# A change to a kernel

A Trainium2 kernel in raw Bass. Each change is traced through the code before it is run; then its result is given, and at the end why.

## The inputs

From the reference program:

~~~python
kernel_name = 'mk_prb_d1_jaxref_r4_55c6e7'
~~~

The reference program's inputs, by name, type and shape:

~~~text
L0_attn_hidden_states: float32 [4, 2048, 256]
L0_attn_Wq: float32 [256, 256]
L0_attn_Wk: float32 [256, 256]
L0_attn_Wv: float32 [256, 256]
L0_attn_conv_q: float32 [256, 4]
L0_attn_conv_k: float32 [256, 4]
L0_attn_conv_v: float32 [256, 4]
L0_attn_W_init: float32 [1, 16, 16, 16]
L0_attn_ln_gamma: float32 [16]
L0_attn_ln_beta: float32 [16]
L0_attn_Wg: float32 [256, 256]
L0_attn_Wo: float32 [256, 256]
L0_ffn_Wr: float32 [256, 16]
L0_ffn_br: float32 [16]
L0_ffn_W1: float32 [16, 256, 256]
L0_ffn_b1: float32 [16, 256]
L0_ffn_g1: float32 [16, 256]
L0_ffn_be1: float32 [16, 256]
L0_ffn_W2: float32 [16, 256, 256]
L0_ffn_b2: float32 [16, 256]
~~~

## The kernel

This version passes the check below. Parts that the changes do not touch are left out, as marked.

~~~python
from contextlib import ExitStack
import concourse.bass as bass
from concourse import mybir
F32 = mybir.dt.float32
F16 = mybir.dt.float16
I32 = mybir.dt.int32
ALU = mybir.AluOpType
ACT = mybir.ActivationFunctionType
X = mybir.AxisListType.X
P = 128
B, L, D = 4, 2048, 256
H, DK = 16, 16
NCH = L // P
W = B * P
NT = B * NCH
E, HID = 16, 256
SCALE_W = 64.0
UNSCALE = 1.0 / SCALE_W
EPS = 1e-5
EPS_NORM = 1e-12
SLOT_TILES = 144
GRP = 4
ZROWS = SLOT_TILES // NCH
# ... lines 24 to 30 stand in the diff
        self.sem, self.per = sem, per
    def at(self, i, k):
        return i * self.per + k
    def wait(self, eng, i, k):
        eng.wait_ge(self.sem, i * self.per + k)
    def wait_before(self, eng, i, back, k):
        if isinstance(i, int):
            if i - back < 0:
                return
        eng.wait_ge(self.sem, (i - back) * self.per + k if isinstance(i, int) else i * self.per + (k - back * self.per))
class Landed:
    def __init__(self, sems):
        self.sems = sems
    def sem(self, i):
        return self.sems[i % len(self.sems)]
    def wait(self, eng, i):
        eng.wait_ge(self.sem(i), 16 * (i // len(self.sems) + 1))
    def wait_before(self, eng, i, back):
        if i >= back:
            self.wait(eng, i - back)
    def wait_all(self, eng, count):
        for n, s in enumerate(self.sems):
# ... lines 53 to 57 left out
class Chain:
    def __init__(self, eng, sem, step, passed=None):
        self.eng, self.sem, self.step, self.i, self.n, self.passed = eng, sem, step, 0, 0, passed
# ... lines 61 to 65 left out
    def wait(self, next_apart=False):
        self.eng.wait_ge(self.sem, self.i * self.step + self.n)
        if next_apart:
            apart(self.eng, self.passed)
    def link(self, ins):
        self.count(ins)
# ... lines 72 to 85 stand in the diff
    xsort = nc.dram_tensor("xsort", (SLOT_TILES * P, 2 * D), F16, kind="Internal").ap()
    ctx = ExitStack()
    with ctx:
        def sb(name, shape, dt=F32, c=ctx):
            return c.enter_context(nc.sbuf_tensor(name, shape, dt))
        def sem(name, c=ctx):
            return c.enter_context(nc.semaphore(name))
        ident = sb("ident", [P, P])
# ... lines 94 to 96 left out
        attention(nc, a, sb, sem, ident, logits, xsort, xrows)
        mid = ExitStack()
        with mid:
# ... lines 100 to 106 left out
            experts(nc, a, sb, sem, ident, xsort, *kept)
        combine(nc, a, sb, sem, wts, slots)
def attention(nc, a, sb_, sem_, ident, logits, xsort, xrows):
    ctx = ExitStack()
    with ctx:
        def sb(name, shape, dt=F32):
            return sb_(name, shape, dt, ctx)
        def sem(name):
            return sem_(name, ctx)
        def sig(name, per):
            return Signal(sem(name), per)
        wh = sb("wh", [P, 4, 2, D], F16)
        wl = sb("wl", [P, 4, 2, D], F16)
        wo = sb("wo", [P, 2, D])
        rh = sb("rh", [P, 2, E], F16)
        rl = sb("rl", [P, 2, E], F16)
        taps = sb("taps", [P, 6, 4])
        gam = sb("gam", [P, 1])
        bet = sb("bet", [P, 1])
        br = sb("br", [P, E])
# ... lines 127 to 134 stand in the diff
        blank = sb("blank", [P, 2 * D], F16)
        raw = sb("raw", [P, B * 2, 32])
        sm = [sb(f"sm{n}", [P, B * 2, 32]) for n in range(2)]
        xs = [sb(f"xs{n}", [P, B, D]) for n in range(2)]
        stats = sb("stats", [P, B, 6])
        mv = sb("mv", [P, B, 2])
        var = sb("var", [P, B])
# ... lines 142 to 145 left out
        xT = [sb(f"xT{n}", [P, 4, W], F16) for n in range(3)]
        pre = sb("pre", [P, 6, B, P + 3])
        acc = [sb(f"acc{n}", [P, 2, W]) for n in range(2)]
        qt = [sb(f"qt{n}", [P, 2, W]) for n in range(2)]
        kt = sb("kt", [P, 2, W])
# ... lines 151 to 157 stand in the diff
        epsq = [sb(f"epsq{n}", [P, B * H]) for n in range(3)]
        ta = sb("ta", [P, B * H])
        tt = sb("tt", [P, B * H])
        ga = sb("ga", [P, B * H], I32)
        rk = sb("rk", [P, B * H])
        gate = [sb(f"gate{n}", [P, 2, W]) for n in range(3)]
        sc = [sb(f"sc{n}", [P, 4, 3, 64]) for n in range(2)]
        oc = [sb(f"oc{n}", [P, 2, W]) for n in range(2)]
        osq = sb("osq", [P, 2, W])
        tb = sb("tb", [P, B * H])
# ... lines 168 to 175 stand in the diff
        banks = [ctx.enter_context(nc.psum_tensor(f"bank{n}", [P, W], F32)) for n in range(3)]
# ... lines 177 to 183 stand in the diff
            @block.sync
            def _(sp):
                for dst, src in ((ident[:], a["ident"]), (taps[:], a["taps"]), (gam[:], a["gam"]), (bet[:], a["bet"]), (br[:], a["br"]),
                                 (causal[:], a["cmask"][:, 0:64]), (bdmask[:], a["bdmask"]), (parity[:], a["parity"]), (wo[:], a["wat"][4])):
                    sp.dma_start(dst, src).then_inc(loaded, 16)
                for r in range(4):
                    rows = slice(32 * r, 32 * r + 32)
                    sp.dma_start(raw[rows, :, :].rearrange("p (b h) c -> p b h c", h=2), a["winit"][rows, :, :, rows]).then_inc(loaded, 16)
# ... lines 192 to 196 left out
                sp.wait_ge(loaded, 13 * 16)
            @block.scalar
            def _(act):
                for m in range(4):
                    act.wait_ge(loaded_w[m % 2], 16 * (m // 2 + 1))
                    act.activation(wh[:, m, :, :].rearrange("p h n -> p (h n)"), wf[m % 2][:, 0, :], ACT.Copy,
                                   scale=SCALE_W).then_inc(split_h, 1)
                act.wait_ge(loaded_r, 16)
                act.activation(rh[:].rearrange("p h n -> p (h n)"), wr32[:, 0, 0:2 * E], ACT.Copy, scale=SCALE_W).then_inc(split_h, 1)
# ... lines 206 to 212 stand in the diff
                    v.scalar_tensor_tensor(out=wl[:, m, :, :].rearrange("p h n -> p (h n)"), in0=wf[m % 2][:, 0, :],
                                           scalar=SCALE_W, in1=wh[:, m, :, :].rearrange("p h n -> p (h n)"),
                                           op0=ALU.mult, op1=ALU.subtract).then_inc(split_l, 1)
                dve.wait_ge(split_h, 5)
                dve.wait_ge(loaded_r, 16)
                v.scalar_tensor_tensor(out=rl[:].rearrange("p h n -> p (h n)"), in0=wr32[:, 0, 0:2 * E], scalar=SCALE_W,
                                       in1=rh[:].rearrange("p h n -> p (h n)"), op0=ALU.mult, op1=ALU.subtract).then_inc(split_l, 1)
# ... lines 220 to 235 stand in the diff
            def _(pool):
# ... lines 237 to 243 stand in the diff
        xt_in = landed("xt_in", 3)
        s_var, s_root, s_nb, s_xn, s_xh, s_xl = (sig("var_ok", 1), sig("root_ok", 1), sig("nb_ok", 1), sig("xn_ok", 4),
                                                 sig("xh_ok", 1), sig("xl_ok", 1))
        s_lg, s_lge = sig("logit_mm", 1), sig("logit_ok", 1)
        s_proj, s_p, s_tap, s_g = sig("proj_mm", 8), sig("pre_ok", 6), sig("tap_ok", 6), sig("gate_ok", 2)
        s_conv, s_hist, s_silu = sig("conv_ok", 6), sig("hist_ok", 1), sig("silu_ok", 3)
        s_qsq, s_ksq, s_km, s_sum, s_epsq, s_ta, s_rk = (sig("qsq_ok", 1), sig("ksq_ok", 1), sig("km_ok", 4), sig("sum_mm", 1),
                                                        sig("epsq_ok", 1), sig("ta_ok", 1), sig("rk_chain", 11))
        s_kT, s_kn, s_vT, s_vp, s_vbd = sig("kT_mm", 2), sig("kn_ok", 2), sig("vT_mm", 2), sig("vp_ok", 2), sig("vbd_ok", 4)
# ... lines 253 to 286 stand in the diff
        def wait_bank(eng, name, i):
            n = turn[name, i]
            if n >= 3:
                before, j = users[n - 3]
                signal, k = freed[before]
                signal.wait(eng, j, k)
                if before[0] == "p":
                    s_p.wait(eng, j, k)
        xt_order = sequence([(9, "route", 2), (A - 6, "att", 1)])
        xt_turn = {at: n for n, at in enumerate(xt_order)}
# ... lines 297 to 300 left out
        block = ctx.enter_context(nc.Block())
        @block.sync
        def _(sp):
            def load(j):
# ... lines 305 to 310 left out
            def load_columns(use):
                def f(i):
                    n = xt_turn[use, i]
                    xr_out.wait(sp, i)
                    if n >= 3:
                        used, j = xt_order[n - 3]
                        (s_lg if used == "route" else s_proj).wait(sp, j, 1 if used == "route" else 8)
                    sp.dma_start_transpose(xT[n % 3][:], xrows[i]).then_inc(xt_in.sem(n), 16)
                return f
            def store_at(i):
                s_at.wait(sp, i, 2)
                sp.dma_start(a["attn_rows"][:, i * P:(i + 1) * P, :].rearrange("b t c -> t b c"), at[:]).then_inc(at_out.sem(i), 16)
            def blank_slots(i):
# ... lines 324 to 330 stand in the diff
        @block.vector
        def _(dve):
            v = nc.vector
            c_n, c_conv, c_k, c_o = Chain(dve, chain_n, 8), Chain(dve, chain_conv, 12), Chain(dve, s_rk.sem, 11), Chain(dve, s_ro.sem, 11)
            def moments(j):
# ... lines 336 to 346 left out
                v.tensor_scalar(var[:], mv[:, :, 1], EPS, None, ALU.add).then_inc(s_var.sem, 1)
# ... lines 348 to 357 left out
            def conv(pair):
                def f(i):
                    c_conv.start(i, 4 * pair)
                    c = acc[pair % 2]
                    for j in range(3):
                        if j:
                            c_conv.wait()
                        for o in range(2):
# ... lines 366 to 370 left out
                            ins = v.scalar_tensor_tensor(out=y, in0=pre[:, blk, :, j:j + P], scalar=taps[:, blk, j:j + 1],
                                                         in1=y, op0=ALU.mult, op1=ALU.add)
# ... lines 373 to 378 left out
                        s_conv.wait(dve, i, 6)
                        v.tensor_copy(pre[:, :, :, 0:3].rearrange("p k b t -> p (k b) t"),
                                      pre[:, :, :, P:P + 3].rearrange("p k b t -> p (k b) t")).then_inc(s_hist.sem, 1)
# ... lines 382 to 397 stand in the diff
                inverse_sqrt(nc, c_k, rk[:], ta[:], tt[:], ga[:])
                c_k.end()
            def values(i):
                for n in range(2):
# ... lines 402 to 405 left out
                    v.tensor_tensor(vp[:, 2 * n:2 * n + 2, :].rearrange("p b (h k) -> p (b h) k", k=DK),
                                    bank(f"vT{n}", i)[:].rearrange("p (h k) -> p h k", k=DK),
                                    rk[:, 2 * n * H:(2 * n + 2) * H][:, :, None].to_broadcast([P, 2 * H, DK]),
                                    ALU.mult).then_inc(s_vp.sem, 1)
            def mask_scores(t):
                def f(i):
                    s_s.wait(dve, i, t + 1)
                    s_cross.wait(dve, i, t + 1)
                    if t < 2:
                        s_o.wait_before(dve, i, 1, 7 + t)
                    else:
                        s_o.wait(dve, i, t - 1)
                    v.tensor_tensor(sc[t % 2][:, :, 0:3:2, :], sbank[:, :, 0:192].rearrange("p r (k s) -> p r k s", s=64)[:, :, 0:3:2, :],
                                    causal[:, None, None, :].to_broadcast([P, 4, 2, 64]), ALU.mult).then_inc(s_sc.sem, 1)
                return f
            def accumulate(i):
                s_u.wait(dve, i, 1)
# ... lines 423 to 434 stand in the diff
                    s_R.wait(dve, i, o + 1)
                    s_wo.wait_before(dve, i, 1, 2)
                    v.scalar_tensor_tensor(out=og[:, o, :], in0=oc[i % 2][:, o, :], scalar=gam[:], in1=bank(f"R{o}", i)[:],
                                           op0=ALU.mult, op1=ALU.mult).then_inc(s_t.sem, 1)
                for o in range(2):
                    s_t.wait(dve, i, o + 1)
                    v.scalar_tensor_tensor(out=og[:, o, :], in0=og[:, o, :], scalar=bet[:], in1=gate[i % 3][:, o, :],
                                           op0=ALU.add, op1=ALU.mult).then_inc(s_og.sem, 1)
            work = {"moments": moments, "bias": bias, "logit": logit, "km": key_masks, "rk": key_norm, "v": values,
                    "raw": accumulate, "ro": out_norm, "og": scale}
            work.update({f"c{n}": conv(n) for n in range(3)})
# ... lines 446 to 453 stand in the diff
            def high(j):
                s_xn.wait(act, j, 4)
                xr_out.wait_before(act, j, 2)
                act.activation(xhl[j % 2][:, :, 0, :], xn[:], ACT.Copy).then_inc(s_xh.sem, 1)
            def evac(blk):
                def f(i):
                    s_proj.wait(act, i, blk + 1)
                    s_hist.wait_before(act, i, 1, 1)
                    src = bank(f"p{blk}", i)[:].rearrange("p (b t) -> p b t", b=B)
                    act.activation(pre[:, blk, :, 3:], src, ACT.Copy, scale=UNSCALE).then_inc(s_p.sem, 1)
                    if blk < 2:
                        s_silu.wait_before(act, i, 1, 3)
                    elif blk >= 4:
                        s_silu.wait(act, i, 1)
                    act.activation(acc[blk // 2 % 2][:, blk % 2, :].rearrange("p (b t) -> p b t", b=B), src, ACT.Copy,
# ... lines 469 to 471 left out
                def f(i):
                    s_proj.wait(act, i, 7 + h)
                    s_og.wait_before(act, i, 3, 2)
                    act.activation(gate[i % 3][:, h, :], bank(f"g{h}", i)[:], ACT.Copy, scale=UNSCALE).then_inc(s_g.sem, 1)
                return f
            def silu(pair):
                def f(i):
                    s_conv.wait(act, i, 2 * pair + 2)
                    if pair == 0:
                        s_o.wait_before(act, i, 2, 8)
                    if pair == 1:
                        s_kT.wait_before(act, i, 1, 2)
                        s_km.wait_before(act, i, 1, 4)
                    if pair == 2:
                        s_vT.wait_before(act, i, 1, 2)
                    act.activation((qt[i % 2], kt, vt)[pair][:], acc[pair % 2][:], ACT.Silu).then_inc(s_silu.sem, 1)
                return f
            def query_squares(i):
# ... lines 490 to 492 left out
            def key_squares(i):
# ... lines 494 to 497 left out
                def f(i):
                    s_kT.wait(act, i, n + 1)
                    s_u.wait_before(act, i, 1, 1)
                    act.activation(kn[:, 2 * n:2 * n + 2, :].rearrange("p b c -> p (b c)"), bank(f"kT{n}", i)[:], ACT.Copy).then_inc(s_kn.sem, 1)
                return f
            def spread(i):
                s_vp.wait(act, i, 2)
                s_o.wait_before(act, i, 1, 8)
                for s in range(2):
                    for e in range(2):
                        src = vp[64 * s:64 * s + 64, :, :].rearrange("p b (k e v) -> p (b k) e v", e=2, v=DK)[:, :, e, :]
                        dst = vbd[64 * e:64 * e + 64, :, s, :, 16 * e:16 * e + 16]
                        act.activation(dst, src.rearrange("p (b k) v -> p b k v", b=B), ACT.Copy).then_inc(s_vbd.sem, 1)
            def cross(t):
                def f(i):
                    s_s.wait(act, i, t + 1)
                    if t < 2:
                        s_o.wait_before(act, i, 1, 7 + t)
                    else:
                        s_o.wait(act, i, t - 1)
                    act.activation(sc[t % 2][:, :, 1, :], sbank[:, :, 64:128], ACT.Copy).then_inc(s_cross.sem, 1)
                return f
            def out(b):
                def f(i):
                    s_o.wait(act, i, 2 * b + 2)
                    src = obank[:, 0:256].rearrange("p (h t) -> p h t", h=2)
                    if b == 0:
                        s_t.wait_before(act, i, 2, 2)
                        s_vm.wait_before(act, i, 1, 1)
# ... lines 527 to 553 stand in the diff
            def root(j):
                s_var.wait(pool, j, 1)
                s_xn.wait_before(pool, j, 2, 4)
                pool.tensor_tensor(rstd[j % 2][:], var[:], half[:], ALU.pow).then_inc(s_root.sem, 1)
            def normal(j):
# ... lines 559 to 562 left out
                for b in range(B):
                    pool.tensor_scalar(xn[:, b, :], xs[j % 2][:, b, :], rstd[j % 2][:, b:b + 1], nbias[j % 2][:, b:b + 1],
                                       ALU.mult, ALU.add).then_inc(s_xn.sem, 1)
# ... lines 566 to 570 left out
            def state(i):
                s_raw.wait(pool, i, 1)
                s_o.wait_before(pool, i, 1, 8)
                pool.tensor_tensor(sm[(i + 1) % 2][:], raw[:], pmask[:, None, :].to_broadcast([P, B * 2, 32]), ALU.mult).then_inc(s_sm.sem, 1)
            work = {"root": root, "normal": normal, "low": low, "state": state}
# ... lines 576 to 578 left out
        def _(pe):
            mm = nc.tensor.matmul
            def route(j):
# ... lines 582 to 584 left out
                for b in range(B):
                    cols = slice(b * P, (b + 1) * P)
                    n = 0
                    for part, w in ((0, rh), (0, rl), (2, rh)):
                        for h in range(2):
                            last = mm(out[:, b * E:(b + 1) * E], x[:, part + h, cols], w[:, h, :], start=n == 0, stop=n == 5)
                            n += 1
                last.then_inc(s_lg.sem, 1)
            def project(blk):
                name = f"p{blk}" if blk < 6 else f"g{blk - 6}"
                def f(i):
# ... lines 596 to 601 left out
                    for w, part in ((wh, 0), (wl, 0), (wh, 2)):
                        for h in range(2):
                            last = mm(bank(name, i)[:], w[:, m, h, o * P:(o + 1) * P], x[:, part + h, :], start=n == 0, stop=n == 5)
                            n += 1
                    last.then_inc(s_proj.sem, 1)
                return f
            def flip_keys(n):
                def f(i):
                    s_silu.wait(pe, i, 2)
                    wait_bank(pe, f"kT{n}", i)
                    for b in range(2):
                        for h in range(2):
                            last = nc.tensor.transpose(bank(f"kT{n}", i)[:, b * 256 + h * P:b * 256 + (h + 1) * P],
                                                       kt[:, h, (2 * n + b) * P:(2 * n + b + 1) * P], ident[:])
                    last.then_inc(s_kT.sem, 1)
                return f
            def sums(i):
                s_qsq.wait(pe, i, 1)
# ... lines 620 to 630 stand in the diff
                    wait_bank(pe, f"vT{n}", i)
                    for b in range(2):
                        for h in range(2):
                            last = mm(bank(f"vT{n}", i)[:, b * 256 + h * P:b * 256 + (h + 1) * P],
                                      vt[:, h, (2 * n + b) * P:(2 * n + b + 1) * P], centre[:], start=True, stop=True)
                    last.then_inc(s_vT.sem, 1)
                return f
            def scores(t):
                def f(i):
# ... lines 640 to 645 left out
                    else:
                        s_sc.wait(pe, i, t)
                        s_cross.wait(pe, i, t)
# ... lines 649 to 655 stand in the diff
            def outputs(t):
                def f(i):
                    b, h = divmod(t, 2)
# ... lines 659 to 669 left out
                    for r in range(4):
                        rows = slice(32 * r, 32 * r + 32)
                        mm(o[rows, h * P:(h + 1) * P], sm[i % 2][rows, 2 * b + h, :], qt[i % 2][rows, h, b * P:(b + 1) * P],
                           start=True, stop=False, skip_group_check=True)
                    s = sc[t % 2]
                    for r in range(4):
                        rows = slice(32 * r, 32 * r + 32)
                        mm(o[rows, h * P:(h + 1) * P], vbd[:, b, 0, 4 * h + r, :], s[:, r, 0:2, :].rearrange("p k s -> p (k s)"),
                           start=False, stop=False, skip_group_check=True)
                    for r in range(4):
                        rows = slice(32 * r, 32 * r + 32)
                        last = mm(o[rows, h * P + 64:(h + 1) * P], vbd[:, b, 1, 4 * h + r, :], s[:, r, 2, :],
                                  start=False, stop=True, skip_group_check=True)
                    last.then_inc(s_o.sem, 1)
                return f
            def update(i):
                s_kn.wait(pe, i, 2)
                s_vp.wait(pe, i, 2)
                wait_bank(pe, "u", i)
                for b in range(B):
                    for h in range(2):
                        for r in range(4):
                            cols = slice(h * P + 32 * r, h * P + 32 * r + 32)
                            last = mm(bank("u", i)[32 * r:32 * r + 32, (2 * b + h) * 32:(2 * b + h + 1) * 32], kn[:, b, cols], vp[:, b, cols],
                                      start=True, stop=True)
                last.then_inc(s_u.sem, 1)
# ... lines 696 to 718 stand in the diff
                    wait_bank(pe, f"wo{n}", i)
                    for b in range(2):
                        for h in range(2):
                            last = mm(bank(f"wo{n}", i)[:, b * 256:(b + 1) * 256], og[:, h, (2 * n + b) * P:(2 * n + b + 1) * P], wo[:, h, :],
# ... lines 723 to 732 stand in the diff
                work[name](i)
def routing(nc, a, sb_, sem_, xsort, xrows, logits, wts, slots, eid, w1h, w1l, w2h, w2l, brow, ones3):
    ctx = ExitStack()
    with ctx:
        def sb(name, shape, dt=F32):
            return sb_(name, shape, dt, ctx)
        def sem(name):
            return sem_(name, ctx)
        prob = sb("prob", [P, NT, E])
        work = sb("work", [P, NT, E])
        pick = [sb(f"pick{n}", [P, NT, E]) for n in range(2)]
        scan = [sb(f"scan{n}", [P, NT, E]) for n in range(2)]
        top = sb("top", [P, 2, NT])
        col = sb("col", [P, NT])
# ... lines 747 to 763 left out
        bank = ctx.enter_context(nc.psum_tensor("rank_bank", [P, 4, 512], F32))
# ... lines 765 to 771 left out
        NC = 2 * E // 2
        def chunk(m):
            src = a["w1"] if m < NC // 2 else a["w2"]
# ... lines 775 to 777 left out
        with nc.Block() as block:
            @block.sync
            def _(sp):
# ... lines 781 to 797 left out
            def _(act):
                act.wait_ge(r_max, 1)
                act.activation(work[:], work[:], ACT.Exp).then_inc(r_exp, 1)
                for m in range(NC):
                    act.wait_ge(w_in[m % 2], 16 * (m // 2 + 1))
                    act.activation(chunk(m)[1][0], stage[m % 2][:], ACT.Copy, scale=SCALE_W).then_inc(w_hi, 1)
            @block.vector
            def _(dve):
# ... lines 806 to 881 left out
            def _(pe):
                pe.wait_ge(r_mask, 1)
                for n, lhs in enumerate((tri, ones)):
                    for k in range(2):
                        last = nc.tensor.matmul(bank[:, 2 * n + k, :], lhs[:], both[:, 32 * k:32 * k + 32, :].rearrange("p t e -> p (t e)"),
                                                start=True, stop=True)
                last.then_inc(r_rank, 1)
# ... lines 889 to 901 left out
def experts(nc, a, sb_, sem_, ident, xsort, eid, w1h, w1l, w2h, w2l, brow, ones3):
    ctx = ExitStack()
    with ctx:
        def sb(name, shape, dt=F32):
            return sb_(name, shape, dt, ctx)
        def sem(name):
            return sem_(name, ctx)
# ... lines 909 to 922 left out
        g1 = sb("g1", [P, 2, E])
        be1 = sb("be1", [P, 2, E])
        def banks(name):
            return [ctx.enter_context(nc.psum_tensor(f"{name}{n}", [P, 512], F32)) for n in range(2)]
        hb, tb, yb = banks("hb"), banks("tb"), banks("yb")
        def sig(name, per):
            return Signal(sem(name), per)
# ... lines 930 to 969 left out
            def _(pool):
                def gelu_low(u, par):
                    f_glh.wait(pool, u, 1)
                    f_y.wait_before(pool, u, 2, 1)
                    pool.tensor_tensor(gll[par][:], gl[par][:], glh[par][:], ALU.subtract).then_inc(f_gll.sem, 1)
                run(pool, [(4, gelu_low)])
# ... lines 976 to 1054 left out
        def sb(name, shape, dt=F32):
            return sb_(name, shape, dt, ctx)
        def sem(name):
            return sem_(name, ctx)
# ... lines 1059 to 1067 left out
        def sig(name, per):
            return Signal(sem(name), per)
# ... lines 1070 to 1092 left out
            def _(act):
                def store(i, par):
                    c_two.wait(act, i, 4)
                    act.dma_start(rows("out", i), xr[par][:]).then_inc(c_out[par], 16)
                run(act, store)
# ... lines 1098 to 1134 left out
    rows = lambda w: w.reshape(2, P, -1).transpose(1, 0, 2)
# ... lines 1136 to 1173 left out
    for name, (shape, dtype) in SCRATCH.items():
# ... lines 1175 to 1178 left out
~~~

## The check

Each version is built for the chip and then run in the instruction-level simulator with its race detector on. The run must end, and the outputs must be finite and agree with the reference within bounds. A version can fail by a data race, a semaphore race, a deadlock, NaN or inf, wrong values, a read of memory that it has not written, or a refusal by the build. The simulator fills memory that was never written with NaN and refuses most reads of bytes that still belong to an earlier tile.

## Change 1, to the kernel above

~~~diff
--- before.py
+++ after.py
@@ -24,7 +24,6 @@
 MAGIC = 1597463007.0
 PLACES = 16
 ATT = 20
-STEPS = 20
 LINKS_F = 16
 class Signal:
     def __init__(self, sem, per):
@@ -72,14 +71,17 @@
         self.wait()
     def end(self):
         assert self.n == self.step, f"{self.sem}: {self.n} links, not {self.step}"
-def inverse_sqrt(nc, chain, y, x, t, guess):
+def inverse_sqrt(nc, chain, y, x, t, guess, final=None, shape=None):
     chain.link(nc.vector.tensor_scalar(guess, x.bitcast(I32), 1, None, ALU.arith_shift_right))
     chain.link(nc.vector.tensor_scalar(guess, guess, -1.0, MAGIC, ALU.mult, ALU.add))
     src = guess.bitcast(F32)
-    for _ in range(3):
+    for n in range(3):
         chain.link(nc.vector.tensor_tensor(t, src, src, ALU.mult))
         chain.link(nc.vector.scalar_tensor_tensor(out=t, in0=t, scalar=-0.5, in1=x, op0=ALU.mult, op1=ALU.mult))
-        chain.link(nc.vector.scalar_tensor_tensor(out=y, in0=t, scalar=1.5, in1=src, op0=ALU.add, op1=ALU.mult))
+        if n == 2 and final is not None:
+            chain.link(nc.vector.scalar_tensor_tensor(out=final, in0=shape(t), scalar=1.5, in1=shape(src), op0=ALU.add, op1=ALU.mult))
+        else:
+            chain.link(nc.vector.scalar_tensor_tensor(out=y, in0=t, scalar=1.5, in1=src, op0=ALU.add, op1=ALU.mult))
         src = y
 def program(nc, a, debug=False):
     xrows = nc.dram_tensor("xrows_hl", (NCH, W, 2 * D), F16, kind="Internal").ap()
@@ -127,8 +129,9 @@
         causal = sb("causal", [P, 64])
         bdmask = sb("bdmask", [P, P])
         centre = sb("centre", [P, P])
-        heads = sb("heads", [P, 8])
-        heads16 = sb("heads16", [P, 8])
+        heads = sb("heads", [P, 2, 32])
+        heads16 = sb("heads16", [P, 32])
+        headsT = sb("headsT", [64, P])
         parity = sb("parity", [P, 2])
         pmask = sb("pmask", [P, 32])
         half = sb("half", [P, B])
@@ -151,7 +154,9 @@
         vt = sb("vt", [P, 2, W])
         qsq = sb("qsq", [P, 2, W])
         ksq = sb("ksq", [P, 2, W])
-        km = sb("km", [P, 2, 8, 2, 64])
+        km = [sb(f"km{n}", [P, 2, 8, 2, 64]) for n in range(2)]
+        sumT = sb("sumT", [P, W])
+        varT = sb("varT", [64, W])
         kn = sb("kn", [P, B, D])
         vp = sb("vp", [P, B, D])
         vbd = sb("vbd", [P, B, 2, 8, 32])
@@ -168,8 +173,8 @@
         ub = sb("ub", [P, B * H])
         gb = sb("gb", [P, B * H], I32)
         ro = sb("ro", [P, B * H])
-        rT = sb("rT", [B * H, P])
-        pick = sb("pick", [B * H, B * 2, P])
+        rop = sb("rop", [P, B, 2, 32])
+        rT = sb("rT", [64, W])
         og = sb("og", [P, 2, W])
         at = sb("at", [P, B, D])
         sbank = ctx.enter_context(nc.psum_tensor("sbank", [P, 4, W], F32))
@@ -177,7 +182,7 @@
         obank = ctx.enter_context(nc.psum_tensor("obank", [P, W], F32))
         loaded, loaded_r, split_h, split_l, ready = (sem(s) for s in ("loaded", "loaded_r", "split_h", "split_l", "ready"))
         loaded_w = [sem(f"loaded_w{n}") for n in range(2)]
-        w_chain = sem("w_chain")
+        w_chain, flipped = sem("w_chain"), sem("flipped")
         wf = [osq, og]
         wr32 = ksq
         with nc.Block() as block:
@@ -206,7 +211,7 @@
             @block.vector
             def _(dve):
                 v = nc.vector
-                c = Chain(dve, w_chain, 9)
+                c = Chain(dve, w_chain, 10)
                 for m in range(4):
                     dve.wait_ge(split_h, m + 1)
                     dve.wait_ge(loaded_w[m % 2], 16 * (m // 2 + 1))
@@ -220,16 +225,18 @@
                 dve.wait_ge(loaded, 13 * 16)
                 c.link(v.tensor_scalar(taps[:, :, 3], taps[:, :, 3], 1.0, UNSCALE, ALU.add, ALU.mult))
                 c.link(v.scalar_tensor_tensor(out=centre[:], in0=bdmask[:], scalar=-1.0 / DK, in1=ident[:], op0=ALU.mult, op1=ALU.add))
-                c.link(v.tensor_copy(heads[:], bdmask[:].rearrange("p (h k) -> p h k", k=DK)[:, :, 0]))
-                c.link(v.tensor_copy(pick[:].rearrange("p n (h k) -> p (n h) k", k=DK),
-                                     ident[0:B * H, 0:B * H][:, :, None].to_broadcast([B * H, B * H, DK])))
-                c.link(v.tensor_scalar(heads16[:], heads[:], 1.0 / DK, None, ALU.mult))
+                c.link(v.memset(heads[:], 0.0))
+                c.link(v.tensor_copy(heads[:, :, 0:8], bdmask[:].rearrange("p (h k) -> p h k", k=DK)[:, None, :, 0].to_broadcast([P, 2, 8])))
+                c.link(v.tensor_scalar(heads16[:], heads[:, 0, :], 1.0 / DK, None, ALU.mult))
+                c.link(v.memset(rop[:], 0.0))
                 c.link(v.tensor_copy(pmask[:].rearrange("p (e k) -> p e k", e=2), parity[:, :, None].to_broadcast([P, 2, DK])))
                 groups = raw[:].rearrange("p n (e k) -> p (n e) k", k=DK)
                 c.link(v.reduce_sum(tb[:, 0:16], groups, axis=X))
                 c.link(v.tensor_scalar(tb[:, 0:16], tb[:, 0:16], 1.0 / DK, None, ALU.mult))
                 c.link(v.tensor_tensor(groups, groups, tb[:, 0:16][:, :, None].to_broadcast([P, 16, DK]), ALU.subtract))
                 c.end()
+                dve.wait_ge(flipped, 1)
+                v.tensor_copy(headsT[:], banks[0][0:64, 0:P]).then_inc(ready, 1)
                 v.tensor_copy(sm[0][:], raw[:]).then_inc(ready, 1)
                 v.memset(pre[:], 0.0).then_inc(ready, 1)
             @block.gpsimd
@@ -237,7 +244,12 @@
                 pool.memset(vbd[:], 0.0).then_inc(ready, 1)
                 pool.memset(half[:], -0.5).then_inc(ready, 1)
                 pool.memset(blank[:], 0.0).then_inc(ready, 1)
-                pool.wait_ge(ready, 5)
+                pool.wait_ge(ready, 6)
+            @block.tensor
+            def _(pe):
+                pe.wait_ge(loaded, 13 * 16)
+                pe.wait_ge(w_chain, 10)
+                nc.tensor.transpose(banks[0][0:64, 0:P], heads[:].rearrange("p o h -> p (o h)"), ident[:]).then_inc(flipped, 1)
         def landed(name, n):
             return Landed([sem(f"{name}{k}") for k in range(n)])
         blanked, x_in, xr_out, at_out = landed("blanked", 1), landed("x_in", 2), landed("xr_out", 2), landed("at_out", 1)
@@ -253,34 +265,24 @@
         s_s, s_sc, s_cross, s_o, s_oe = (sig("score_mm", 8), sig("score_ok", 8), sig("cross_ok", 8), sig("o_mm", 8), sig("o_out", 8))
         s_u, s_raw, s_sm = sig("u_mm", 1), sig("raw_ok", 1), sig("sm_ok", 1)
         s_vm, s_ve, s_ro, s_R, s_t, s_og = (sig("var_mm", 1), sig("ve_ok", 1), sig("ro_chain", 11), sig("R_mm", 2), sig("t_ok", 2), sig("og_ok", 2))
+        s_sume, s_sumT, s_vare, s_varT = sig("sum_out", 1), sig("sum_T", 1), sig("var_out", 1), sig("var_T", 1)
         s_rT, s_rTe, s_wo, s_at = sig("rT_mm", 1), sig("rT_ok", 1), sig("wo_mm", 2), sig("at_ok", 2)
         chain_n, chain_conv = sem("chain_n"), sem("chain_conv")
         def sequence(pieces):
-            out = []
-            for s in range(STEPS):
-                for p in range(PLACES):
-                    for place, name, rate in pieces:
-                        if rate == 1 and place % PLACES == p:
-                            i = s - place // PLACES
-                        elif rate == 2 and place % (PLACES // 2) == p % (PLACES // 2):
-                            i = (s * PLACES + p - place) // (PLACES // 2)
-                        else:
-                            continue
-                        if 0 <= i < NCH:
-                            out.append((name, i))
-            return out
+            at = sorted((place + i * PLACES / rate, n, name, i) for n, (place, name, rate) in enumerate(pieces) for i in range(NCH))
+            return [(name, i) for _, _, name, i in at]
         A = ATT
-        pe_order = sequence([(12, "route", 2)]
-                            + [(A + n, f"p{k}", 1) for k, n in enumerate((0, 2, 4, 6, 8, 10))]
-                            + [(A + 12, "g0", 1), (A + 13, "g1", 1), (A + 10, "kT0", 1), (A + 11, "kT1", 1), (A + 11, "sums", 1),
-                               (A + 14, "vT0", 1), (A + 14, "vT1", 1)]
+        pe_order = sequence([(A + 18 + 2 * t, f"o{t}", 1) for t in range(8)]
                             + [(A + 16 + 2 * t, f"s{t}", 1) for t in range(8)]
-                            + [(A + 18 + 2 * t, f"o{t}", 1) for t in range(8)]
-                            + [(A + 20, "u", 1), (A + 34, "var", 1), (A + 36, "rT", 1), (A + 37, "R0", 1), (A + 37, "R1", 1), (A + 39, "wo0", 1), (A + 39, "wo1", 1)])
-        freed = {"route": (s_lge, 1), "g0": (s_g, 1), "g1": (s_g, 2), "kT0": (s_kn, 1), "kT1": (s_kn, 2), "sums": (s_ta, 1),
-                 "vT0": (s_vp, 1), "vT1": (s_vp, 2), "u": (s_raw, 1), "var": (s_ve, 1), "rT": (s_rTe, 1), "R0": (s_t, 1), "R1": (s_t, 2), "wo0": (s_at, 1), "wo1": (s_at, 2)}
+                            + [(A + 2 * k + 1, f"p{k}", 1) for k in range(6)]
+                            + [(A + 13, "g0", 1), (A + 15, "g1", 1), (A + 11, "kT0", 1), (A + 12, "kT1", 1), (A + 12, "sums", 1), (A + 13, "sumT", 1),
+                               (A + 14, "vT0", 1), (A + 15, "vT1", 1), (12, "route", 2),
+                               (A + 20, "u", 1), (A + 34, "var", 1), (A + 35, "varT", 1), (A + 37, "rT", 1), (A + 38, "R", 1),
+                               (A + 40, "wo0", 1), (A + 41, "wo1", 1)])
+        freed = {"route": (s_lge, 1), "g0": (s_g, 1), "g1": (s_g, 2), "kT0": (s_kn, 1), "kT1": (s_kn, 2), "sums": (s_sume, 1), "sumT": (s_ta, 1),
+                 "vT0": (s_vp, 1), "vT1": (s_vp, 2), "u": (s_raw, 1), "var": (s_vare, 1), "varT": (s_ve, 1), "rT": (s_rTe, 1), "R0": (s_t, 1), "R1": (s_t, 2), "wo0": (s_at, 1), "wo1": (s_at, 2)}
         freed.update({f"p{k}": (s_tap, k + 1) for k in range(6)})
-        users = [at for at in pe_order if at[0] in freed]
+        users = [(n, i) for name, i in pe_order for n in (("R0", "R1") if name == "R" else (name,)) if n in freed]
         turn = {at: n for n, at in enumerate(users)}
         def bank(name, i):
             return banks[turn[name, i] % 3]
@@ -324,7 +326,7 @@
                 rows = xsort[i * ZROWS * P:(i + 1) * ZROWS * P, :]
                 sp.dma_start(rows.rearrange("(p j) c -> p j c", p=P), blank[:, None, :].to_broadcast([P, ZROWS, 2 * D])).then_inc(blanked.sem(i), 16)
             work = {"blank": blank_slots, "load": load, "rows": store_rows, "route": load_columns("route"), "att": load_columns("att"), "out": store_at}
-            for name, i in sequence([(0, "load", 2), (8, "rows", 2), (9, "route", 2), (A - 6, "att", 1), (A + 41, "out", 1), (A + 4, "blank", 1)]):
+            for name, i in sequence([(0, "load", 2), (8, "rows", 2), (9, "route", 2), (A - 6, "att", 1), (A + 43, "out", 1), (A + 4, "blank", 1)]):
                 work[name](i)
             for ring in (blanked, xr_out, at_out):
                 ring.wait_all(sp, NCH)
@@ -382,16 +384,19 @@
                 return f
             def key_masks(i):
                 s_silu.wait(dve, i, 2)
-                s_s.wait_before(dve, i, 1, 8)
+                s_s.wait_before(dve, i, 2, 8)
                 for o in range(2):
                     for e in range(2):
-                        v.tensor_scalar(km[:, o, :, e, :], kt[:, o, :].rearrange("p (k s) -> p k s", s=64),
+                        v.tensor_scalar(km[i % 2][:, o, :, e, :], kt[:, o, :].rearrange("p (k s) -> p k s", s=64),
                                         parity[:, e:e + 1], None, ALU.mult).then_inc(s_km.sem, 1)
             def key_norm(i):
-                s_sum.wait(dve, i, 1)
+                s_sumT.wait(dve, i, 1)
                 s_ve.wait_before(dve, i, 3, 1)
-                v.tensor_scalar(epsq[i % 3][:], bank("sums", i)[:, 0:64], EPS_NORM, EPS, ALU.add, ALU.mult).then_inc(s_epsq.sem, 1)
-                v.tensor_scalar(ta[:], bank("sums", i)[:, 64:128], EPS_NORM, None, ALU.add).then_inc(s_ta.sem, 1)
+                sums = bank("sumT", i)[:].rearrange("p (b g h) -> p b g h", b=B, g=4)
+                v.tensor_scalar(epsq[i % 3][:].rearrange("p (b o h) -> p b o h", b=B, o=2), sums[:, :, 0:2, 0:8], EPS_NORM, EPS,
+                                ALU.add, ALU.mult).then_inc(s_epsq.sem, 1)
+                v.tensor_scalar(ta[:].rearrange("p (b o h) -> p b o h", b=B, o=2), sums[:, :, 2:4, 0:8], EPS_NORM, None,
+                                ALU.add).then_inc(s_ta.sem, 1)
                 s_ta.wait(dve, i, 1)
                 s_vp.wait_before(dve, i, 1, 2)
                 c_k.start(i)
@@ -423,12 +428,13 @@
                 s_sm.wait_before(dve, i, 1, 1)
                 v.tensor_tensor(raw[:], raw[:], bank("u", i)[:, 0:256].rearrange("p (n c) -> p n c", c=32), ALU.add).then_inc(s_raw.sem, 1)
             def out_norm(i):
-                s_vm.wait(dve, i, 1)
-                v.tensor_tensor(tb[:], epsq[i % 3][:], bank("var", i)[:, 0:64], ALU.add).then_inc(s_ve.sem, 1)
+                s_varT.wait(dve, i, 1)
+                v.tensor_tensor(tb[:].rearrange("p (b o h) -> p b o h", b=B, o=2), epsq[i % 3][:].rearrange("p (b o h) -> p b o h", b=B, o=2),
+                                bank("varT", i)[:, 0:256].rearrange("p (b o h) -> p b o h", b=B, o=2)[:, :, :, 0:8], ALU.add).then_inc(s_ve.sem, 1)
                 s_ve.wait(dve, i, 1)
                 s_rT.wait_before(dve, i, 1, 1)
                 c_o.start(i)
-                inverse_sqrt(nc, c_o, ro[:], tb[:], ub[:], gb[:])
+                inverse_sqrt(nc, c_o, ro[:], tb[:], ub[:], gb[:], rop[:, :, :, 0:8], lambda t: t.rearrange("p (b o h) -> p b o h", b=B, o=2))
                 c_o.end()
             def scale(i):
                 for o in range(2):
@@ -446,8 +452,8 @@
             work.update({f"m{t}": mask_scores(t) for t in range(8)})
             for name, i in sequence([(A + 17 + 2 * t, f"m{t}", 1) for t in range(8)]
                                     + [(3, "moments", 2), (5, "bias", 2), (13, "logit", 2)]
-                                    + [(A + 4, "c0", 1), (A + 8, "c1", 1), (A + 12, "c2", 1), (A + 15, "km", 1), (A + 13, "rk", 1), (A + 15, "v", 1),
-                                       (A + 21, "raw", 1), (A + 35, "ro", 1), (A + 38, "og", 1)]):
+                                    + [(A + 5, "c0", 1), (A + 9, "c1", 1), (A + 13, "c2", 1), (A + 14, "km", 1), (A + 14, "rk", 1), (A + 16, "v", 1),
+                                       (A + 21, "raw", 1), (A + 36, "ro", 1), (A + 39, "og", 1)]):
                 work[name](i)
         @block.scalar
         def _(act):
@@ -527,27 +533,35 @@
                     act.activation(oc[i % 2][:, :, b * P:(b + 1) * P], src, ACT.Copy).then_inc(s_oe.sem, 1)
                     act.activation(osq[:, :, b * P:(b + 1) * P], src, ACT.Square).then_inc(s_oe.sem, 1)
                 return f
+            def sum_rows(i):
+                s_sum.wait(act, i, 1)
+                s_sumT.wait_before(act, i, 1, 1)
+                act.activation(sumT[:], bank("sums", i)[:], ACT.Copy).then_inc(s_sume.sem, 1)
+            def var_rows(i):
+                s_vm.wait(act, i, 1)
+                s_varT.wait_before(act, i, 1, 1)
+                act.activation(varT[:], bank("var", i)[0:64, :], ACT.Copy).then_inc(s_vare.sem, 1)
             def root_rows(i):
                 s_rT.wait(act, i, 1)
                 s_R.wait_before(act, i, 1, 2)
-                act.activation(rT[:], bank("rT", i)[0:B * H, 0:P], ACT.Copy).then_inc(s_rTe.sem, 1)
+                act.activation(rT[:], bank("rT", i)[0:64, :], ACT.Copy).then_inc(s_rTe.sem, 1)
             def evac_out(i):
                 at_out.wait_before(act, i, 1)
                 for n in range(2):
                     s_wo.wait(act, i, n + 1)
                     act.activation(at[:, 2 * n:2 * n + 2, :].rearrange("p b c -> p (b c)"), bank(f"wo{n}", i)[:], ACT.Copy).then_inc(s_at.sem, 1)
-            work = {"high": high, "qsq": query_squares, "ksq": key_squares, "spread": spread, "rT": root_rows, "at": evac_out}
+            work = {"high": high, "qsq": query_squares, "ksq": key_squares, "spread": spread, "rT": root_rows, "sums": sum_rows, "var": var_rows, "at": evac_out}
             work.update({f"e{k}": evac(k) for k in range(6)})
             work.update({f"g{h}": evac_gate(h) for h in range(2)})
             work.update({f"silu{n}": silu(n) for n in range(3)})
             work.update({f"kn{n}": keys(n) for n in range(2)})
             work.update({f"x{t}": cross(t) for t in range(8)})
             work.update({f"out{b}": out(b) for b in range(B)})
-            for name, i in sequence([(A + 37, "rT", 1), (A + 40, "at", 1)] + [(A + 20 + 4 * b, f"out{b}", 1) for b in range(B)]
+            for name, i in sequence([(A + 34, "var", 1), (A + 37, "rT", 1), (A + 42, "at", 1)] + [(A + 20 + 4 * b, f"out{b}", 1) for b in range(B)]
                                     + [(A + 17 + 2 * t, f"x{t}", 1) for t in range(8)]
-                                    + [(A + 1 + 2 * k, f"e{k}", 1) for k in range(6)]
-                                    + [(7, "high", 2), (A + 13, "g0", 1), (A + 14, "g1", 1), (A + 5, "silu0", 1), (A + 9, "silu1", 1), (A + 13, "silu2", 1),
-                                       (A + 6, "qsq", 1), (A + 10, "ksq", 1), (A + 11, "kn0", 1), (A + 12, "kn1", 1), (A + 16, "spread", 1)]):
+                                    + [(A + 2 + 2 * k, f"e{k}", 1) for k in range(6)]
+                                    + [(7, "high", 2), (A + 14, "g0", 1), (A + 16, "g1", 1), (A + 6, "silu0", 1), (A + 10, "silu1", 1), (A + 14, "silu2", 1),
+                                       (A + 7, "qsq", 1), (A + 11, "ksq", 1), (A + 12, "kn0", 1), (A + 13, "kn1", 1), (A + 12, "sums", 1), (A + 17, "spread", 1)]):
                 work[name](i)
         @block.gpsimd
         def _(pool):
@@ -620,11 +634,16 @@
                 s_ksq.wait(pe, i, 1)
                 wait_bank(pe, "sums", i)
                 for n, sq in enumerate((qsq, ksq)):
-                    for b in range(B):
-                        for h in range(2):
-                            col = n * 64 + b * H + h * 8
-                            last = mm(bank("sums", i)[:, col:col + 8], sq[:, h, b * P:(b + 1) * P], heads[:], start=True, stop=True)
+                    for h in range(2):
+                        g = 2 * n + h
+                        last = mm(bank("sums", i)[32 * g:32 * g + 32, :], heads[:, 0, :], sq[:, h, :], start=True, stop=True)
                 last.then_inc(s_sum.sem, 1)
+            def flip_sums(i):
+                s_sume.wait(pe, i, 1)
+                wait_bank(pe, "sumT", i)
+                for b in range(B):
+                    last = nc.tensor.transpose(bank("sumT", i)[:, b * P:(b + 1) * P], sumT[:, b * P:(b + 1) * P], ident[:])
+                last.then_inc(s_sumT.sem, 1)
             def flip_values(n):
                 def f(i):
                     s_silu.wait(pe, i, 3)
@@ -649,7 +668,7 @@
                     for s, cols in enumerate((slice(0, P), slice(P, 192))):
                         for r in range(4):
                             rows = slice(32 * r, 32 * r + 32)
-                            last = mm(sbank[:, r, cols], km[rows, h, 2 * b + s, :, :].rearrange("p e s -> p (e s)"),
+                            last = mm(sbank[:, r, cols], km[i % 2][rows, h, 2 * b + s, :, :].rearrange("p e s -> p (e s)"),
                                       qt[i % 2][rows, h, b * P + 64 * s:(b + 1) * P], start=True, stop=True)
                     last.then_inc(s_s.sem, 1)
                 return f
@@ -696,23 +715,28 @@
             def variances(i):
                 s_oe.wait(pe, i, 8)
                 wait_bank(pe, "var", i)
+                for h in range(2):
+                    last = mm(bank("var", i)[32 * h:32 * h + 32, :], heads16[:], osq[:, h, :], start=True, stop=True)
+                last.then_inc(s_vm.sem, 1)
+            def flip_variances(i):
+                s_vare.wait(pe, i, 1)
+                wait_bank(pe, "varT", i)
                 for b in range(B):
-                    for h in range(2):
-                        last = mm(bank("var", i)[:, b * H + h * 8:b * H + h * 8 + 8], osq[:, h, b * P:(b + 1) * P], heads16[:],
-                                  start=True, stop=True)
-                last.then_inc(s_vm.sem, 1)
+                    last = nc.tensor.transpose(bank("varT", i)[:, b * 64:(b + 1) * 64], varT[:, b * P:(b + 1) * P], ident[0:64, 0:64])
+                last.then_inc(s_varT.sem, 1)
             def flip_roots(i):
                 s_ro.wait(pe, i, 11)
                 wait_bank(pe, "rT", i)
-                nc.tensor.transpose(bank("rT", i)[0:B * H, 0:P], ro[:], ident[:]).then_inc(s_rT.sem, 1)
-            def roots(h):
-                def f(i):
-                    s_rTe.wait(pe, i, 1)
+                for b in range(B):
+                    last = nc.tensor.transpose(bank("rT", i)[0:64, b * P:(b + 1) * P], rop[:, b, :, :].rearrange("p o h -> p (o h)"), ident[:])
+                last.then_inc(s_rT.sem, 1)
+            def roots(i):
+                s_rTe.wait(pe, i, 1)
+                for h in range(2):
                     wait_bank(pe, f"R{h}", i)
-                    for b in range(B):
-                        last = mm(bank(f"R{h}", i)[:, b * P:(b + 1) * P], pick[:, 2 * b + h, :], rT[:], start=True, stop=True)
-                    last.then_inc(s_R.sem, 1)
-                return f
+                for h in range(2):
+                    rows = slice(32 * h, 32 * h + 32)
+                    mm(bank(f"R{h}", i)[:], headsT[rows, :], rT[rows, :], start=True, stop=True).then_inc(s_R.sem, 1)
             def project_out(n):
                 def f(i):
                     s_og.wait(pe, i, 2)
@@ -723,10 +747,10 @@
                                       start=h == 0, stop=h == 1)
                     last.then_inc(s_wo.sem, 1)
                 return f
-            work = {"route": route, "sums": sums, "u": update, "var": variances, "rT": flip_roots}
+            work = {"route": route, "sums": sums, "u": update, "sumT": flip_sums, "var": variances, "varT": flip_variances, "rT": flip_roots, "R": roots}
             work.update({f"p{k}": project(k) for k in range(6)})
             for n in range(2):
-                work.update({f"g{n}": project(6 + n), f"kT{n}": flip_keys(n), f"vT{n}": flip_values(n), f"R{n}": roots(n), f"wo{n}": project_out(n)})
+                work.update({f"g{n}": project(6 + n), f"kT{n}": flip_keys(n), f"vT{n}": flip_values(n), f"wo{n}": project_out(n)})
             work.update({f"s{t}": scores(t) for t in range(8)})
             work.update({f"o{t}": outputs(t) for t in range(8)})
             for name, i in pe_order:
~~~

### Trace

1. Hunks in order.
- `STEPS` goes. `inverse_sqrt` gains `final`/`shape`.
- `heads` is [P,2,32], `heads16` [P,32], `headsT` [64,P] new. `km` doubles, `sumT`, `varT`, `rop` are new, `rT` widens to [64,W], `pick` goes.
- Setup: `w_chain` 9 to 10, `flipped` new, a PE transpose into `banks[0]`, `ready` 5 to 6.
- Four signals are new; `sequence` is rewritten; PE order, `freed` and `users` change; "out" moves to A+43.
- DVE: `key_masks`, `key_norm`, `out_norm`, places. ACT: `sum_rows`, `var_rows`, wider `root_rows`, places.
- PE: `sums`, `flip_sums`, `km[i % 2]`, `variances`, `flip_variances`, `flip_roots`, `roots`.

2. Setup counts. Links: taps, centre, memset heads, copy heads, heads16, memset rop, pmask, reduce_sum, tensor_scalar, tensor_tensor: 10, equal to `Chain(dve, w_chain, 10)`. PE waits 10, then transposes and raises `flipped`; DVE waits it only after `c.end()`, so neither waits in a circle. `ready` gets 3 from pool and 3 from DVE (headsT, sm, pre): 6. `ident` is covered by `loaded` at 13*16 (9 + 4 DMAs). PE completion reaches pool through `flipped` and `ready`.

3. Are all bytes written before PE reads them? `heads` is zeroed, then columns 0:8 get `bdmask` [P,1,8] broadcast to [P,2,8]. `headsT` row 32*o+h is 1 where p//16 == h, rows 8..31 of each group 0. `rop` is zeroed, then only columns 0:8 rewritten. No unwritten byte enters a matmul.

4. `inverse_sqrt`: 2 + 9 links = 11 either way. On n==2 `src` is `ro`, written at n=1; `final` and `shape(t)` are both [P,4,2,8]. Values are unchanged, only the target moves.

5. Layout. `sums` writes rows 32g..32g+32 for g=0..3, all 128 partitions, 512 fp32 columns, exactly one bank. `flip_sums` gives per b 128 columns (g,32). `key_norm` views "p (b g h)" with g 0:2 for q and 2:4 for k, 0:8 heads: order b,o,h, as `epsq` and `rk` use. `varT` gives 4 blocks of 64 columns, read as (b,o,32)[0:8]; K=64 matches `ident[0:64,0:64]`. `roots`: operands both start at partition 32h, K=32, result row p takes head p//16 of half h. Numerically equal to the old path. Each DVE tensor_tensor has at most one PSUM input.

6. `roots` runs two row tiles that may overlap. PSUM rule in the Trainium skill: different row tiles must not write one bank at once. R0 and R1 are consecutive in `users`, so their indices differ by 1 mod 3: two banks. Both `wait_bank` calls precede both matmuls.

7. `sequence`: old time s*16+p equals place+16i (rate 1) or place+8i (rate 2); the sort key is the same, ties by piece index. Last time 63+240=303 is under the old 320, so nothing is gained or lost.

8. Steady PE window c (offset from A, mod 16): t0 o7(c-2), s0(c-1), route; t1 p0(c); t2 o0, s1, var(c-2); t3 p1, varT; t4 o1, s2, u(c-1); t5 p2, rT; t6 o2, s3, R; t7 p3; t8 o3, s4, route, wo0; t9 p4, wo1; t10 o4, s5; t11 p5, kT0; t12 o5, s6, kT1, sums; t13 g0, sumT; t14 o6, s7, vT0; t15 g1, vT1. That is 24 users.

9. Can a bank wait close a cycle? Taking n-3:
- varT waits p0, freed by e0 at ACT t2, itself after `var` at ACT t2, which needs only PE var.
- p2 waits p1: e1 at ACT t4, after out0, which needs o1 at PE t4, issued earlier.
- R0 waits u: raw at DVE t5, after m2 and c0 (e1). R1 waits p2: e2 at ACT t6, after rT evac and x2, needing nothing from PE at or after R.
- p3 waits rT's evac; route(2c+2) and wo0 wait `og` at DVE t7, after R.
- p5 waits wo0: `at` at ACT t10, after wo1 at PE t9. wo1 waits logit at DVE t9.
- sums waits p5: e5 at ACT t12, behind out2 (o5, ahead on PE). ACT `sums` stands after e5.
- g0 waits kn0 at ACT t12, listed before `sums`; sumT waits kn1 at ACT t13; vT1 waits `s_ta` at DVE t14, after sumT.
- next route waits vT0: v at DVE t0, its first half needing vT0 at t14.
All point backwards.

10. Sync: att(c+1) at t10 waits `s_proj` 8 of c, i.e. g1 at t15. Loads behind it feed moments at DVE t15 and route at t0; g1's own bank wait needs only g0's evac, and what is queued ahead of g1 on PE needs none of these loads, so the queue frees itself. At start and tail users drop out, so n-3 reaches further back: R1 in window 16 waits raw(15) at DVE t5, before R at t6. No cycle there.

11. Reuse. `km[i % 2]` waits `s_s` of i-2 through 8. `sumT` waits `s_sumT` of i-1, `varT` `s_varT`, `rT` `s_R` 2, and `rop` `s_rT` of i-1 ahead of the chain. Bank "sums" is freed by `s_sume`, "var" by `s_vare`, "sumT" by `s_ta`, whose read follows the epsq read on the FIFO VectorE, "varT" by `s_ve`. `osq` still waits `s_vm`. `epsq` three deep waits `s_ve` of i-3.

12. The hidden lines hold the waits of `scores`, `outputs` and `values`; the printed signals they could name keep their counts. Space: growth is about 11.3 KiB (km 8, sumT and varT 4, rop 1, rT 1.5, headsT and heads under 1, minus pick 4); the printed attention tiles come to roughly 180 KiB with the hidden ones estimated, well under 208. PSUM stays at 4+1+3 banks.

13. Weighing: no fault found. The riskiest new access is the paired R0/R1 write on two row tiles, closed by `wait_bank(pe, f"R{h}", i)` for both and consecutive turns; next is the reordered schedule, whose bank-wait edges all go back. The forecast is a pass.

Verdict before the run: it passes the check (chance of passing: 83 in 100).

### Result

The version passed the check. It also gave the right result on a Trainium2 chip.

## Why change 1 passed

A near version deadlocked:

~~~text
DeadlockException: Deadlock detected!
simulate(): machine quiescent with 22 timeline(s) still parked — deadlock:
  Core 0: PE waits for DVE, DVE waits for ACT, ACT waits for PE.
  The program has branches, so an instruction said to be still to come may never run.
  Core 0: PE is stuck at I-6002 (Matmult, kernel.py:758): logit_ok (Sem125) is 6 and must be >= 7. DVE I-776 (TensorScalarPtr, kernel.py:369) would add 1, but comes 4 instructions after I-770, where DVE is stuck; 9 more instructions would add to it.
[cut]
~~~

From that version to this one (the hunks that bear on the fault; 3 others are left out):

~~~diff
--- before.py
+++ after.py
@@ -570,5 +558,5 @@
             work.update({f"x{t}": cross(t) for t in range(8)})
             work.update({f"out{b}": out(b) for b in range(B)})
-            for name, i in sequence([(A + 34, "var", 1), (A + 37, "rT", 1), (A + 41, "at", 1)] + [(A + 20 + 4 * b, f"out{b}", 1) for b in range(B)]
+            for name, i in sequence([(A + 34, "var", 1), (A + 37, "rT", 1), (A + 42, "at", 1)] + [(A + 20 + 4 * b, f"out{b}", 1) for b in range(B)]
                                     + [(A + 17 + 2 * t, f"x{t}", 1) for t in range(8)]
                                     + [(A + 2 + 2 * k, f"e{k}", 1) for k in range(6)]
~~~

The tightest place is PE `wo1`. Around it the bank users run route (slot 8), `wo0` (8), `p4` (9), `wo1` (9), so `wo1` takes the bank that route held three turns earlier and waits `s_lge`. For i = 0, `wo1` sits at 20+41 = 61 and route(6) at 12+48 = 60, so PE needs `logit_ok` >= 7, exactly the wait printed.

DVE issues `logit`(6) at 13+48 = 61, behind `m4`(1), also at 61 and listed earlier. `m4` waits `s_cross`, raised by ACT's `x4`(1) at 61.

In the near version `(A + 41, "at", 1)` puts `at`(0) at 61 and lists it before the `x` pieces. ACT then waits there for `wo1`, `x4` is never issued, and `m4` and `logit` stay behind it. That gives PE on DVE, DVE on ACT, ACT on PE, as the message says. The exact DVE and ACT instructions are likely, not named.

With `(A + 42, "at", 1)`, `x4` precedes `at`, so `m4`, `logit` and `wo1` proceed. The rule comes from the code: each engine's list is issued in order, so a blocking wait holds everything behind it. The old `sequence` loops and the sorted form give the same order here, the last time being 303 against 320; that edit does not explain the deadlock.

The trace in hindsight. The forecast was right. Step 9 decided it: it found "wo1 waits logit at DVE t9" and placed `at` at "ACT t10, after wo1 at PE t9", both correct. It stopped one link short: it did not follow `logit` back through `m4` to ACT's `x4` at slot 9, so "All point backwards" was true but not shown for the edge that broke in the near version. Step 12's 180 KiB rested on estimated left-out tiles; the simulator pass and chip result settle that it fits. Step 13 named the paired R writes as riskiest, whereas the near run points to the `at` place.

To carry over. When places in hand-ordered engine queues move, follow each bank wait through everything queued ahead of its releasing instruction on the other engines, including pieces at the same place, where list order decides.
